# A change to a kernel

A Trainium2 kernel in raw Bass. Each change is traced through the code before it is run; then its result is given, and at the end why.

## The inputs

The reference program's inputs, by name, type and shape:

~~~text
L0_attn_a_x: float32 [4, 512, 128]
L0_attn_a_random_phases: float32 [128]
L0_attn_a_W_mag: float32 [128, 128]
L0_attn_a_b_mag: float32 [128]
L0_attn_a_W_q: float32 [128, 128]
L0_attn_a_b_q: float32 [128]
L0_attn_a_ln_g: float32 [512]
L0_attn_a_ln_b: float32 [512]
L0_attn_a_W1: float32 [256, 512]
L0_attn_a_b1: float32 [256]
L0_attn_a_W2: float32 [128, 256]
L0_attn_a_b2: float32 [128]
L0_attn_b_Wq: float32 [128, 128]
L0_attn_b_bq: float32 [128]
L0_attn_b_Wk: float32 [128, 128]
L0_attn_b_bk: float32 [128]
L0_attn_b_Wv: float32 [128, 128]
L0_attn_b_bv: float32 [128]
L0_ffn_gate_w: float32 [16, 128]
L0_ffn_shared_wg: float32 [128, 256]
L0_ffn_shared_wu: float32 [128, 256]
L0_ffn_shared_wd: float32 [256, 128]
L0_ffn_exp_wg: float32 [16, 128, 128]
L0_ffn_exp_wu: float32 [16, 128, 128]
L0_ffn_exp_wd: float32 [16, 128, 128]
L1_attn_a_in_proj_w: float32 [4, 384, 128]
L1_attn_a_in_proj_b: float32 [4, 384]
L1_attn_a_out_w: float32 [4, 128, 128]
L1_attn_a_out_b: float32 [4, 128]
L1_attn_a_up_w: float32 [3, 128, 128]
L1_attn_a_up_b: float32 [3, 128]
L1_attn_b_ln1_g: float32 [128]
L1_attn_b_ln1_b: float32 [128]
L1_attn_b_ln2_g: float32 [128]
L1_attn_b_ln2_b: float32 [128]
L1_attn_b_att_time_mix: float32 [1, 1, 128]
L1_attn_b_att_combined_mix: float32 [1, 1, 128]
L1_attn_b_time_decay: float32 [128]
L1_attn_b_time_first: float32 [128]
L1_attn_b_Wk: float32 [128, 128]
L1_attn_b_Wv: float32 [128, 128]
L1_attn_b_Wr: float32 [128, 128]
L1_attn_b_Wo: float32 [128, 128]
L1_attn_b_ffn_time_mix: float32 [1, 1, 128]
L1_attn_b_ffn_combined_mix: float32 [1, 1, 128]
L1_attn_b_Fk: float32 [512, 128]
L1_attn_b_Fv: float32 [128, 512]
L1_attn_b_Fr: float32 [128, 128]
L1_ffn_gate_w: float32 [8, 128]
L1_ffn_w1: float32 [8, 352, 128]
L1_ffn_w3: float32 [8, 352, 128]
L1_ffn_w2: float32 [8, 128, 352]
~~~

## The kernel

This version passes the check below. Parts that the changes do not touch are left out, as marked.

~~~python
from contextlib import ExitStack
import numpy as np
import concourse.bass as bass
from concourse import mybir
F32 = mybir.dt.float32
F32R = mybir.dt.float32r
BF16 = mybir.dt.bfloat16
ACT = mybir.ActivationFunctionType
ALU = mybir.AluOpType
AX = mybir.AxisListType
P = 128
B = 4
S = 512
NT = B * S
CH = 512
NC = NT // CH
TILES = NT // P
HEADS = 16
HD = P // HEADS
# ... lines 20 to 27 left out
class Signal:
    def __init__(self, sem, step=1):
        self.sem, self.step, self.base = sem, step, CREDIT * step
    def at(self, n):
        return n * self.step + self.base
    def advance(self, n):
        self.base += n * self.step
class Chain:
    def __init__(self, eng, signal, it=0, per=0):
        self.eng, self.own, self.first, self.n = eng, signal, it * per, 0
    def link(self, ins):
        self.n += 1
        ins.then_inc(self.own.sem, 1)
        self.eng.wait_ge(self.own.sem, self.own.at(self.first + self.n))
class Kernel:
    def __init__(self, nc, args, stack):
        self.nc, self.args, self.stack = nc, args, stack
        self.counts = {}
        self.names = 0
    def sb(self, name, shape, dt=F32, stack=None):
        self.names += 1
        return (stack or self.stack).enter_context(self.nc.sbuf_tensor(f"{name}_{self.names}", shape, dt))
    def ps(self, name, shape, dt=F32, stack=None):
        self.names += 1
        return (stack or self.stack).enter_context(self.nc.psum_tensor(f"{name}_{self.names}", shape, dt))
    def scratch(self, name, shape):
        self.names += 1
        return self.nc.dram_tensor(f"{name}_{self.names}", shape, BF16).ap()
    def count_of(self, name):
        return self.counts[name]
SIGNALS = {
    "tensor": ["centred", "variance", "weights_turned", "gate_up", "routed_rows", "mlp_out", "magnitude_product", "angle_product", "context_mean", "hidden_product", "projection", "rotation", "values_turned", "peak_scores", "peaks_turned", "scores", "context_sums", "sums_spread", "level_product"],
# ... lines 60 to 66 stand in the diff
        for name in names:
            k.counts[name] = Signal(k.stack.enter_context(k.nc.semaphore(name)), 16 if owner == "dma" else 1)
    with k.nc.Block() as block:
        def opened(owner):
            def program(eng):
                for name in SIGNALS[owner]:
                    eng.sem_inc(k.counts[name].sem, k.counts[name].base)
            return program
        block.tensor(opened("tensor"))
# ... lines 76 to 78 left out
        block.sync(opened("dma"))
def layernorm(k, src, dst, gain=None, shift=None, also=None, routing=None, sigmoid_next=False):
    nc = k.nc
    centred, variance, squared, logs, rstd = (k.count_of(n) for n in ("centred", "variance", "squared", "logs", "rstd"))
    normed, step = k.count_of("normed"), k.count_of("dve_step")
    with ExitStack() as st:
# ... lines 85 to 88 left out
        with nc.Block() as block:
# ... lines 90 to 118 left out
            def _(dve):
                for c in range(NC):
                    cols = slice(c * CH, (c + 1) * CH)
                    dve.wait_ge(rstd.sem, rstd.at(c + 1))
                    dve.tensor_tensor(dst[:, cols], xc[:, c, :], rs[:, c, :], ALU.mult).then_inc(normed.sem, 1)
                for c in range(NC if gain is not None else 0):
                    cols = slice(c * CH, (c + 1) * CH)
                    dve.wait_ge(normed.sem, normed.at(c + 1))
                    dve.tensor_scalar(dst[:, cols], dst[:, cols], gain, shift, ALU.mult, ALU.add).then_inc(step.sem, 1)
                if also and "vector" in also:
                    also["vector"](dve)
            if also and "gpsimd" in also:
                block.gpsimd(also["gpsimd"])
            if also:
                block.sync(also["sync"])
# ... lines 134 to 142 stand in the diff
    width = 2 * 3 * P
    pieces = tiles // 2
    def part(n):
# ... lines 146 to 176 stand in the diff
    if alone:
        return {"gpsimd": both_parts, "sync": load}, done
    return {"scalar": round_high, "gpsimd": rest_of(0), "vector": rest_of(1), "sync": load}, done
def routed_mlp(k, x, logits, room, hi, lo, w_hi, w_lo, tiles, experts, top, rows, softmax):
    nc = k.nc
    turned, gate_up = k.count_of("weights_turned"), k.count_of("gate_up")
    rowsig, out_sum = k.count_of("routed_rows"), k.count_of("mlp_out")
    probs_ready, routed, step = k.count_of("gate_probs"), k.count_of("routed"), k.count_of("dve_step")
    x_high = k.count_of("x_high")
    silu, h_hi, h_lo, weighted, silu_up, residual = (k.count_of(n) for n in ("silu", "h_hi", "h_lo", "weighted", "silu_up", "residual"))
    wide = k.route_rows
    with ExitStack() as st:
# ... lines 189 to 196 left out
        with nc.Block() as block:
# ... lines 198 to 205 left out
            def _(act):
                if softmax:
                    act.wait_ge(k.count_of("silu_up").sem, k.count_of("silu_up").at(1))
# ... lines 209 to 211 left out
                for c in range(NC):
                    cols = slice(c * CH, (c + 1) * CH)
                    act.activation(hi[:, cols], x[:, cols], ACT.Copy).then_inc(x_high.sem, 1)
# ... lines 215 to 219 left out
            def _(dve):
# ... lines 221 to 224 left out
                if softmax:
                    chain.link(dve.tensor_reduce(peak[:, :], logits[:, :, :], AX.X, ALU.max))
                    dve.tensor_tensor(rest[:, :, :], logits[:, :, :], over(peak), ALU.subtract).then_inc(silu_up.sem, 1)
# ... lines 228 to 253 left out
                dve.tensor_tensor(split[:, :, 64:64 + experts], wts[:, :, :], split[:, :, 32:32 + experts], ALU.subtract).then_inc(routed.sem, 1)
# ... lines 255 to 271 left out
    with ExitStack() as st:
# ... lines 273 to 283 left out
        def number(i, half, j):
            m = half * tiles + j
            return i * (PAIR * tiles) + m, m % RING, m % 2
        with nc.Block() as block:
            @block.tensor
            def _(pe):
# ... lines 290 to 301 left out
                def down(i, half, j):
                    n, slot, _ = number(i, half, j)
# ... lines 304 to 333 left out
            def _(act):
                def gates(n, slot, bank):
                    act.wait_ge(gate_up.sem, gate_up.at(n + 1))
                    act.activation(sg[:, slot, :], g_ps[:, bank, :], ACT.Silu).then_inc(silu.sem, 1)
                def high(n, slot):
                    act.wait_ge(weighted.sem, weighted.at(n + 1))
                    act.activation(hh[:, slot, :], hw[:, slot, :], ACT.Copy).then_inc(h_hi.sem, 1)
# ... lines 341 to 351 left out
            def _(dve):
                def add(chunk, bank):
                    cols = bass.ts(chunk, CH)
                    dve.wait_ge(out_sum.sem, out_sum.at(chunk + 1))
                    dve.tensor_tensor(k.X[:, cols], k.X[:, cols], o_ps[:, bank, :], ALU.add).then_inc(residual.sem, 1)
                def pair(i, after):
                    for half, j, n, slot, bank in tiles_of(i):
                        dve.wait_ge(silu.sem, silu.at(n + 1))
                        dve.wait_ge(rowsig.sem, rowsig.at(n + 1))
                        dve.tensor_tensor(hw[:, slot, :], sg[:, slot, :], u_ps[:, bank, :], ALU.mult).then_inc(silu_up.sem, 1)
                        dve.wait_ge(silu_up.sem, silu_up.at(n + 1))
                        dve.tensor_tensor(hw[:, slot, :], hw[:, slot, :], r_ps[:, bank, :], ALU.mult).then_inc(weighted.sem, 1)
# ... lines 364 to 370 left out
            def _(pool):
                with pool.Fori(0, NC // PAIR) as i:
                    for half, j, n, slot, bank in tiles_of(i):
                        pool.wait_ge(h_hi.sem, h_hi.at(n + 1))
                        pool.tensor_tensor(hl[:, slot, :], hw[:, slot, :], hh[:, slot, :].bitcast(F32), ALU.subtract).then_inc(h_lo.sem, 1)
# ... lines 376 to 386 left out
    for part in TURN:
        chain.link(dve.scalar_tensor_tensor(out=angle, in0=turns, scalar=-part, in1=angle, op0=ALU.mult, op1=ALU.add))
    chain.link(dve.tensor_scalar(angle, angle, ALMOST_PI, -ALMOST_PI, ALU.min, ALU.max))
def phase_memory(k, x, mats, vec, positions, also):
    nc = k.nc
    sig = k.count_of
    with ExitStack() as st:
# ... lines 394 to 403 left out
        with ExitStack() as st2:
# ... lines 405 to 410 left out
            with nc.Block() as block:
# ... lines 412 to 418 left out
                def _(act):
# ... lines 420 to 424 left out
                    with act.Fori(0, B) as b:
                        act.wait_ge(sig("magnitude_product").sem, sig("magnitude_product").at(b + 1))
                        act.activation(mag[:, bass.ts(b, S)], m_ps[:, b, :], ACT.Sigmoid, bias=vec("b_mag")).then_inc(sig("sigmoids").sem, 1)
# ... lines 428 to 466 left out
                def _(pool):
                    pool.wait_ge(sig("sines").sem, sig("sines").at(3))
                    with pool.Fori(0, B) as b:
                        cols = bass.ts(b, S)
                        pool.wait_ge(sig("magnitudes").sem, sig("magnitudes").at(b + 1))
                        pool.tensor_tensor(wx[:, cols], mag[:, cols], x[:, cols], ALU.mult).then_inc(sig("pool_step").sem, 1)
                        pool.wait_ge(sig("pool_step").sem, sig("pool_step").at(b + 1))
# ... lines 474 to 530 left out
        with ExitStack() as st2:
# ... lines 532 to 538 left out
            with nc.Block() as block:
# ... lines 540 to 589 left out
                def _(dve):
                    def centre(b):
                        cols = slice(b * S, (b + 1) * S)
                        dve.wait_ge(sig("context_mean").sem, sig("context_mean").at(b + 1))
                        for f in range(4):
                            dve.tensor_tensor(context[:, f, cols], context[:, f, cols], mu[:, b % 2, :], ALU.subtract).then_inc(sig("context_centred").sem, 1)
# ... lines 596 to 620 left out
PARTS = 3
PAIRS = PARTS * PARTS
STACK = PAIRS * HD
HALF = HEADS // 2
GROUP = HALF // 2
# ... lines 626 to 633 left out
        self.x, self.ctx, self.seq, self.chunks, self.chunk, self.weight, self.bias = x, ctx, seq, chunks, chunk, weight, bias
        self.tile = min(P, seq)
        self.tokens = chunks * chunk
        self.after, self.first = None, 0
# ... lines 638 to 641 left out
class Unit:
    def __init__(self, level, c, half, looped=False):
        self.level, self.c, self.half, self.looped = level, c, half, looped
        self.number = (level.first + c) * 2 + half
        self.cols = bass.ts(c, level.chunk)
    def following(self, by):
        over, half = divmod(self.half + by, 2)
        c = self.c + over if over else self.c
        if self.looped or c < self.level.chunks:
            return Unit(self.level, c, half)
        return Unit(self.level.after, c - self.level.chunks, half) if self.level.after else None
def attention(k, levels, rope=None, residual=False):
    nc = k.nc
    sig = k.count_of
    per = PER
    for level, after in zip(levels, levels[1:]):
        level.after, after.first = after, level.first + level.chunks
    chunks = levels[-1].first + levels[-1].chunks
# ... lines 660 to 662 left out
    for level in levels:
        level.parts_dram = k.scratch("parts", [2, level.chunks * PARTS * HD, HEADS * level.chunk])
    with ExitStack() as st:
        for level in levels:
            level.values = k.sb("values", [P, level.chunks * per, P], stack=st)
            level.sums = k.sb("sums", [P, level.tokens], stack=st)
        queries = k.sb("queries", [P, 2, HALF * big], BF16, stack=st)
        keys = k.sb("keys", [P, 2, HALF * big], BF16, stack=st)
        spread = k.sb("spread", [P, 2 * per, VWIDE], F32R, stack=st)
        for level in levels:
            level.queries, level.keys = (a[:, :, 0:HALF * level.chunk].rearrange("p s (h t) -> p s h t", t=level.chunk) for a in (queries, keys))
        def columns(tile, slot, first, stride, width, bits=False):
            out = []
            for g in range(HALF // GROUP):
                at = g * GROUP * VCOLS + first
                a = spread[0:tile, slot, at:at + GROUP * stride]
                if bits:
# ... lines 680 to 685 stand in the diff
            vt = k.ps("vt", [P, 512], stack=st2)
            biased = k.sb("biased", [P, 3, big], stack=st2)
# ... lines 688 to 697 stand in the diff
                    def project(level, c, n):
                        chunk, tile = level.chunk, level.tile
                        for w in range(3):
                            pe.wait_ge(sig("projected").sem, sig("projected").at(n * 3 + w - 2))
                            pe.matmul(proj[:, w, 0:chunk], level.weight(w), level.x[:, bass.ts(c, chunk)], start=True, stop=True).then_inc(sig("projection").sem, 1)
                        if rope:
                            for w in range(2):
                                pe.wait_ge(sig("projected").sem, sig("projected").at(n * 3 + w + 1))
                                pe.wait_ge(sig("rotated").sem, sig("rotated").at(n))
                                pe.matmul(rot[:, w, 0:chunk], rope[0], biased[:, w, 0:chunk], start=True, stop=True).then_inc(sig("rotation").sem, 1)
# ... lines 708 to 712 left out
                    every_chunk(pe, project)
                @block.scalar
                def _(act):
                    def biases(level, c, n):
                        for w in range(3):
                            act.wait_ge(sig("projection").sem, sig("projection").at(n * 3 + w + 1))
                            if w < 2:
                                act.wait_ge(sig("biased_used").sem, sig("biased_used").at(n))
                            else:
                                act.wait_ge(sig("values_turned").sem, sig("values_turned").at(n))
                            act.activation(biased[:, w, 0:level.chunk], proj[:, w, 0:level.chunk], ACT.Identity, bias=level.bias(w)).then_inc(sig("projected").sem, 1)
                    every_chunk(act, biases)
                @block.vector
                def _(dve):
                    steps = 2 + (2 if rope else 0)
                    def parts(level, c, n):
                        chunk, tile = level.chunk, level.tile
# ... lines 730 to 732 left out
                        dve.wait_ge(sig("parts_made").sem, sig("parts_made").at(n))
                        if rope:
# ... lines 735 to 737 left out
                            dve.tensor_tensor(src, rot[:, :, 0:chunk], sines, ALU.mult).then_inc(sig("rotated").sem, 1)
                            dve.wait_ge(sig("rotated").sem, sig("rotated").at(n + 1))
                            chain.link(dve.tensor_tensor(src, src, rest, ALU.add))
                        at = [level.parts[:, c, i:2 * PARTS:PARTS, :] for i in range(PARTS)]
                        chain.link(dve.tensor_copy(at[0], src))
                        dve.tensor_tensor(rest, src, at[0], ALU.subtract).then_inc(sig("biased_used").sem, 1)
                        dve.wait_ge(sig("biased_used").sem, sig("biased_used").at(n + 1))
                        chain.link(dve.tensor_copy(at[1], rest))
                        dve.tensor_tensor(at[2], rest, at[1], ALU.subtract).then_inc(sig("parts_made").sem, 1)
                        assert chain.n == steps
                        dve.wait_ge(sig("values_turned").sem, sig("values_turned").at(n + 1))
                        dve.tensor_copy(level.values[0:tile, bass.ts(c, per), :], vt[0:tile, :].rearrange("p (t n) -> p t n", n=P)).then_inc(sig("values_kept").sem, 1)
                    every_chunk(dve, parts)
                    sig("dve_step").advance(chunks * steps)
                @block.gpsimd
                def _(pool):
                    chain = Chain(pool, sig("pool_step"))
                    chain.link(pool.memset(keys[64:P, :, :], 1.0))
                    for level in levels:
                        chain.link(pool.memset(level.sums[:, :], 1.0))
                    chain.link(pool.memset(spread[:, :, :].bitcast(F32), 0.0))
                    for ones in columns(P, slice(0, 2 * per), SUMS, VCOLS + 1, 1):
                        chain.link(pool.memset(ones.bitcast(F32), 1.0))
# ... lines 761 to 777 stand in the diff
            s_ps, m_ps, o_ps = banks[:, 0:4, :], banks[:, 4:6, :], banks[:, 6:8, :]
            peaks_as_rows = m_ps[0:PARTS * HALF, 0, :].bitcast(BF16)
            p_hi = k.sb("p_hi", [P, RINGS, 2, longest], F32R, stack=st2)
            p_lo = k.sb("p_lo", [P, RINGS, 2, longest], F32R, stack=st2)
            probs = k.sb("probs", [P, RINGS, 2, longest], stack=st2)
            unit_values = k.sb("unit_values", [P, per, HALF * HD], stack=st2)
            by_low = k.sb("by_low", [GROUP * HD, 2, big], stack=st2)
# ... lines 785 to 794 stand in the diff
            def first_bank(u, h):
                return 4 * (h % 2) if u == 0 else 4
            def on_pool(m, tile_):
                return tile_ == 1 or m in (0, 3, 5, 6)
            made = {"pool": [0], "dve": [0]}
            for m in range(HALVES):
                for who in made:
                    made[who].append(made[who][-1] + sum(on_pool(m, t) == (who == "pool") for t in range(2)))
            def units(eng, body):
                for level in levels:
                    if level.chunks > 1:
                        with eng.Fori(0, level.chunks - 1) as c:
                            for half in range(2):
# ... lines 808 to 814 stand in the diff
                after = unit.following(1)
                return (after, n + by - HALVES) if after else None
            def peak_blocks(unit, n):
                half_ = BLOCKS // 2
                if n < PEAKS_BY and unit.following(1):
                    return [(unit.following(1), half_ + b) for b in range(n * half_ // PEAKS_BY, (n + 1) * half_ // PEAKS_BY)]
                if n >= PEAKS_FROM and unit.following(2):
                    steps, n = HALVES - PEAKS_FROM, n - PEAKS_FROM
                    return [(unit.following(2), b) for b in range(n * half_ // steps, (n + 1) * half_ // steps)]
                return []
            with nc.Block() as block:
                @block.tensor
                def _(pe):
                    def stack_in(unit, group):
                        came = sig(f"stack_in_{unit.half * 2 + group}")
                        pe.wait_ge(came.sem, came.at((unit.number - unit.half + 2) * (DMAS // 2)))
                    def peak_scores(unit, block_):
                        h, t = divmod(block_, per)
                        g, slot, tile = unit.level, unit.half, unit.level.tile
                        pe.wait_ge(sig("peak_found").sem, sig("peak_found").at(unit.number * BLOCKS + block_ - 1))
                        if block_ % (BLOCKS // 2) == 0:
                            stack_in(unit, h // GROUP)
                        if block_ == 0:
                            pe.wait_ge(sig("peak_rows").sem, sig("peak_rows").at(unit.number))
                        pe.matmul(m_ps[0:tile, t % 2, 0:g.seq], g.queries[0:STACK, slot, h, t * tile:(t + 1) * tile],
                                  g.keys[0:STACK, slot, h, g.keys_of(t)], start=True, stop=True).then_inc(sig("peak_scores").sem, 1)
                    def first_peaks(u, h):
                        g, tile = start[u].level, start[u].level.tile
                        pe.wait_ge(sig("peak_found").sem, sig("peak_found").at((u * HALF + h - (1 - u)) * per))
# ... lines 844 to 851 left out
                    def peaks_turned(unit):
                        tile = unit.level.tile
                        pe.wait_ge(sig("peaks_split").sem, sig("peaks_split").at(unit.number + 1))
# ... lines 855 to 857 left out
                    def scores(unit, m):
                        g, slot, tile = unit.level, unit.half, unit.level.tile
                        if m == 0:
                            pe.wait_ge(sig("peaks_in").sem, sig("peaks_in").at(unit.number + 1))
                        pe.wait_ge(sig("probs").sem, sig("probs").at(unit.number * HALVES + m - 1))
# ... lines 863 to 865 left out
                        last.then_inc(sig("scores").sem, 1)
                    def context(unit, m, between):
                        g, u, tile = unit.level, unit.number, unit.level.tile
                        bank, first = divmod(m, BANK)
# ... lines 870 to 909 left out
                def _(act):
                    def peak_rows_kept(unit):
                        act.wait_ge(sig("peaks_turned").sem, sig("peaks_turned").at(unit.number + 1))
                        act.wait_ge(sig("peaks_out").sem, sig("peaks_out").at(unit.number))
                        act.activation(peak_rows[:, 0:unit.level.chunk], peaks_as_rows[:, 0:unit.level.chunk], ACT.Copy).then_inc(sig("peak_rows").sem, 1)
                    def exponentials(unit, m):
                        tile, seq = unit.level.tile, unit.level.seq
                        act.wait_ge(sig("context_sums").sem, sig("context_sums").at(unit.number * HALVES + m + 1 - RINGS))
                        act.wait_ge(sig("scores").sem, sig("scores").at(unit.number * HALVES + m + 1))
                        of = s_ps[0:tile, m % 2 * 2:m % 2 * 2 + 2, 0:seq]
                        act.activation(probs[0:tile, m % RINGS, :, 0:seq], of, ACT.Exp, scale=SOFTMAX_SCALE)
                        act.activation(p_hi[0:tile, m % RINGS, :, 0:seq], of, ACT.Exp, scale=SOFTMAX_SCALE).then_inc(sig("probs").sem, 1)
                    def kept(unit, bank):
                        u, chunk = unit.number, unit.level.chunk
                        at = (unit.half * 2 + bank) * 32
                        act.wait_ge(sig("context_kept").sem, sig("context_kept").at(u * 2 + bank - 1))
                        act.wait_ge(sig("context_sums").sem, sig("context_sums").at(u * HALVES + (bank + 1) * BANK))
                        act.activation(by_low[:, bank, 0:chunk], o_ps[LOW:SUMS, bank, 0:chunk], ACT.Copy).then_inc(sig("context_low").sem, 1)
                        act.activation(unit.level.sums[at:at + GROUP, unit.cols], o_ps[SUMS:VCOLS, bank, 0:chunk], ACT.Copy).then_inc(sig("sums_kept").sem, 1)
# ... lines 929 to 942 left out
                def _(dve):
                    steps = 4
                    def found(unit, block_):
                        h, t = divmod(block_, per)
                        tile = unit.level.tile
                        dve.wait_ge(sig("peak_scores").sem, sig("peak_scores").at(unit.number * BLOCKS + block_ + 1))
                        dve.tensor_reduce(peak[0:tile, t, h:h + 1], m_ps[0:tile, t % 2, 0:unit.level.seq], AX.X, ALU.max).then_inc(sig("peak_found").sem, 1)
                    def first_found(u, h):
                        tile = start[u].level.tile
                        dve.wait_ge(sig("peak_scores").sem, sig("peak_scores").at(u * BLOCKS + (h + 1) * per))
                        of = banks[0:tile, first_bank(u, h):first_bank(u, h) + per, 0:start[u].level.seq]
                        dve.tensor_reduce(peak[0:tile, :, h], of, AX.X, ALU.max).then_inc(sig("peak_found").sem, per)
                    def split(unit):
# ... lines 956 to 965 left out
                        dve.tensor_tensor(at[2], peak[0:tile, :, :], at[1], ALU.subtract).then_inc(sig("peaks_split").sem, 1)
                    def low(unit, m):
                        tile, seq = unit.level.tile, unit.level.seq
                        dve.wait_ge(sig("probs").sem, sig("probs").at(unit.number * HALVES + m + 1))
                        for t in range(2):
                            if not on_pool(m, t):
                                at = (slice(0, tile), m % RINGS, t, slice(0, seq))
                                dve.tensor_tensor(p_lo[at], probs[at], p_hi[at].bitcast(F32), ALU.subtract).then_inc(sig("probs_low").sem, 1)
                    def kept(unit, bank):
                        at = (unit.half * 2 + bank) * 32
                        dve.wait_ge(sig("context_low").sem, sig("context_low").at(unit.number * 2 + bank + 1))
# ... lines 977 to 1002 left out
                def _(pool):
                    def split_heads(a):
                        return [a[:, :, g * GROUP * HD:(g + 1) * GROUP * HD].rearrange("p t (h w) -> p t h w", w=HD) for g in range(HALF // GROUP)]
                    def values_spread(unit):
                        u, tile, half = unit.number, unit.level.tile, unit.half
                        pool.wait_ge(sig("context_sums").sem, sig("context_sums").at(u * HALVES - HALVES))
                        slot = slice(half * per, (half + 1) * per)
                        of = unit.level.values[0:tile, bass.ts(unit.c, per), half * HALF * HD:(half + 1) * HALF * HD]
                        pool.tensor_copy(unit_values[0:tile, :, :], of).then_inc(sig("pool_step").sem, 1)
                        for to, v in zip(columns(tile, slot, 0, VCOLS + HD, HD), split_heads(of)):
                            pool.tensor_copy(to, v).then_inc(sig("pool_step").sem, 1)
                        pool.wait_ge(sig("pool_step").sem, sig("pool_step").at(u * 3 + 3))
                        for to, v, hi in zip(columns(tile, slot, LOW, VCOLS + HD, HD), split_heads(unit_values[0:tile, :, :]), columns(tile, slot, 0, VCOLS + HD, HD, bits=True)):
                            last = pool.tensor_tensor(to, v, hi, ALU.subtract)
                        last.then_inc(sig("values_spread").sem, 1)
                    def work(unit):
                        tile, seq = unit.level.tile, unit.level.seq
                        for m in range(HALVES):
                            for t in range(2):
                                if on_pool(m, t):
                                    at = (slice(0, tile), m % RINGS, t, slice(0, seq))
                                    pool.wait_ge(sig("probs").sem, sig("probs").at(unit.number * HALVES + m + 1))
                                    pool.tensor_tensor(p_lo[at], probs[at], p_hi[at].bitcast(F32), ALU.subtract).then_inc(sig("probs_low_pool").sem, 1)
                            if m == BANK and unit.following(1):
                                values_spread(unit.following(1))
                    values_spread(start[0])
# ... lines 1029 to 1047 stand in the diff
                        sp.dma_start(peaks_dram[slot, :, 0:g.chunk], peak_rows[:, 0:g.chunk]).then_inc(sig("peaks_out").sem, 16)
# ... lines 1049 to 1063 stand in the diff
            for name, total in (("peak_found", n * BLOCKS), ("peak_scores", n * BLOCKS), ("peaks_split", n), ("peaks_turned", n), ("peak_rows", n),
                                ("peaks_out", n), ("peaks_in", n), ("scores", n * HALVES), ("probs", n * HALVES), ("context_sums", n * HALVES),
                                ("probs_low", n * made["dve"][-1]), ("probs_low_pool", n * made["pool"][-1]), ("context_low", 2 * n),
                                ("context_kept", 2 * n), ("sums_kept", 2 * n), ("values_spread", n), ("pool_step", 3 * n),
                                *[(f"stack_in_{s}", chunks * DMAS) for s in range(4)]):
                sig(name).advance(total)
        with ExitStack() as st2:
            per_row = k.ps("per_row", [P, chunks, 512], stack=st2)
            every = [(level, c, slice(c * level.chunk, (c + 1) * level.chunk)) for level in levels for c in range(level.chunks)]
            with nc.Block() as block:
                @block.tensor
                def _(pe):
                    for n, (level, c, cols) in enumerate(every):
                        pe.wait_ge(sig("rstd").sem, sig("rstd").at(n + 1))
                        pe.matmul(per_row[:, n, 0:level.chunk], k.head_rows[:, :], level.sums[:, cols], start=True, stop=True).then_inc(sig("sums_spread").sem, 1)
# ... lines 1079 to 1110 left out
    sig = k.count_of
    with ExitStack() as st:
        ps = k.ps("level_ps", [P, 4, 512], stack=st)
        level = [k.sb(f"level{l}", [P, NT >> l], stack=st) for l in range(LEVELS)]
# ... lines 1115 to 1169 left out
def mixed(dve, sig, out, x, coef, b):
# ... lines 1171 to 1173 left out
    dve.tensor_scalar(out[:, bass.ts(b, S)], x[:, bass.ts(b, S)], coef[:, 0:1], None, ALU.mult).then_inc(n.sem, 1)
# ... lines 1175 to 1183 left out
    chain.link(dve.scalar_tensor_tensor(out=coef[:, 1:2], in0=combined_mix, scalar=first_half, in1=coef[:, 1:2], op0=ALU.mult, op1=ALU.add))
    chain.link(dve.tensor_scalar(coef[:, 2:3], combined_mix, second_half, None, ALU.mult))
def time_mix(k, x, out, mats, vec):
    nc = k.nc
    sig = k.count_of
    with ExitStack() as st:
# ... lines 1190 to 1200 left out
        with nc.Block() as block:
# ... lines 1202 to 1216 left out
            def _(act):
# ... lines 1218 to 1222 left out
                for b in range(B):
                    cols = slice(b * S, (b + 1) * S)
                    act.wait_ge(sig("projection").sem, sig("projection").at(b * 3 + 3))
                    act.activation(val[:, cols], v_ps[:, b % 2, :], ACT.Copy).then_inc(sig("values_copied").sem, 1)
                    act.activation(gate[:, cols], r_ps[:, b % 2, :], ACT.Copy).then_inc(sig("values_copied").sem, 1)
# ... lines 1228 to 1282 left out
    sig = k.count_of
# ... lines 1284 to 1349 left out
MATS = {
# ... lines 1351 to 1359 left out
def build(nc, args):
    with ExitStack() as stack:
        k = Kernel(nc, args, stack)
        open_signals(k)
        sig = k.count_of
# ... lines 1365 to 1374 left out
        def mat(name):
            group = next(g for g, names in MATS.items() if name in names)
            return mats[group][:, MATS[group].index(name), :]
        def load_mats(group, st):
            mats[group] = k.sb(f"mats_{group}", [P, len(MATS[group]), P], stack=st)
            def load(sp):
                arrived = sig("mats_in")
                sp.dma_start(mats[group][:, :, :], args["mats_" + group]).then_inc(arrived.sem, 16)
                sp.wait_ge(arrived.sem, arrived.at(1))
# ... lines 1384 to 1389 left out
        with nc.Block() as block:
            @block.sync
            def _(sp):
                loads = [(k.X[:, :], args["x"]), (vecs[:, :], args["vecs"]), (mats["kept"][:, :, :], args["mats_kept"]), (k.head_rows[:, :], args["head_rows"]),
                         (gates[:, :], args["gates"]), (k.ident_bf[:, :], args["ident_bf"].bitcast(BF16))]
                for to, of in loads:
                    sp.dma_start(to, of).then_inc(sig("inputs_in").sem, 16)
                sp.wait_ge(sig("inputs_in").sem, sig("inputs_in").at(len(loads)))
                sig("inputs_in").advance(len(loads))
            @block.vector
            def _(dve):
                for to, value in ((k.mean_of, 1 / P), (k.mean_of_4, 1 / (4 * P)), (k.eps, EPS), (k.tiny, 1e-8), (k.half_pi, float(np.pi / 2))):
                    dve.memset(to[:, :], value)
        def layer_weights(st, tiles):
            hi = k.sb("w_hi", [P, tiles * 3 * P], F32R, stack=st)
            lo = k.sb("w_lo", [P, tiles * 3 * P], F32R, stack=st)
            rows = k.sb("rows", [P, tiles, P], BF16, stack=st)
# ... lines 1407 to 1413 stand in the diff
                also["sync"](sp)
                sp.wait_ge(sig("consts_in").sem, sig("consts_in").at(1))
                sig("consts_in").advance(1)
            return {**also, "sync": loads}, done
        def mlp(w, tiles, experts, top, gate, softmax):
            hi, lo, rows = w
            with ExitStack() as st:
                room = ExitStack()
# ... lines 1422 to 1426 left out
                routed_mlp(k, xn, logits, room, x_hi, x_lo, hi, lo, tiles, experts, top, rows, softmax)
        def table_in(to, of):
            def load(sp):
                arrived = sig("consts_in")
                sp.dma_start(to, of).then_inc(arrived.sem, 16)
                sp.wait_ge(arrived.sem, arrived.at(1))
# ... lines 1433 to 1455 left out
        with ExitStack() as st:
            layernorm(k, k.X, xn, also=load_mats("levels", st))
            contexts = [xn, *[k.sb(f"context{l}", [P, NT >> l], stack=st) for l in range(1, LEVELS)]]
            with ExitStack() as st2:
                coarse = {l: k.sb(f"coarse{l}", [P, NT >> l], stack=st2) for l in range(1, LEVELS)}
                sampled(k, xn[:, :], {l: c[:, :] for l, c in coarse.items()})
                levels = []
                for l in range(LEVELS):
                    seq = S >> l
                    chunk = min(CH, B * seq)
# ... lines 1466 to 1484 left out
        with nc.Block() as block:
            @block.sync
            def _(sp):
                sp.dma_start(args["out"], k.X[:, :]).then_inc(sig("out_stored").sem, 16)
                sp.wait_ge(sig("out_stored").sem, sig("out_stored").at(1))
# ... lines 1490 to 1514 left out
def laid_out(inputs):
# ... lines 1516 to 1546 left out
    def mlp(gate, up, down):
        n = gate.shape[1] // P
        parts = gate.reshape(P, n, P), up.reshape(P, n, P), down.reshape(n, P, P).transpose(1, 0, 2)
        return np.stack(parts, axis=2).reshape(P, n * 3 * P)
# ... lines 1551 to 1569 left out
~~~

## The check

Each version is built for the chip and then run in the instruction-level simulator with its race detector on. The run must end, and the outputs must be finite and agree with the reference within bounds. A version can fail by a data race, a semaphore race, a deadlock, NaN or inf, wrong values, a read of memory that it has not written, or a refusal by the build. The simulator fills memory that was never written with NaN and refuses most reads of bytes that still belong to an earlier tile.

## Change 1, to the kernel above

~~~diff
--- before.py
+++ after.py
@@ -60,7 +60,7 @@
     "scalar": ["squared", "weights_high", "logs", "rstd", "x_high", "gate_probs", "gate_exp", "silu", "h_hi", "sines", "sigmoids", "gelus", "projected", "values_copied", "peak_rows", "probs", "context_low", "sums_kept", "level_kept"],
     "vector": ["dve_step", "weights_low_odd", "normed", "routed", "weighted", "residual", "silu_up", "angles", "angle_reduced", "magnitudes", "magnitude_sum", "memories", "context_centred", "context_normed", "rotated", "values_kept", "parts_made", "biased_used", "peak_found", "peaks_split", "stacks_set", "upsampled", "mix_step", "mixed", "key_clamped", "averaged", "probs_low", "context_kept"],
     "gpsimd": ["pool_step", "weights_rounded", "weights_low_even", "h_lo", "probs_low_pool", "weighted_waves", "values_spread", "key_values", "gated"],
-    "dma": ["inputs_in", "weights_in_0", "weights_in_1", "weights_in_2", "weights_in_3", "consts_in", "mats_in", "out_stored", "parts_stored", "stack_in_0", "stack_in_1", "stack_in_2", "stack_in_3", "peaks_out", "peaks_in"],
+    "dma": ["inputs_in", "weights_in_0", "weights_in_1", "weights_in_2", "weights_in_3", "weights_in_4", "weights_in_5", "weights_in_6", "weights_in_7", "first_parts_stored", "consts_in", "mats_in", "out_stored", "parts_stored", "stack_in_0", "stack_in_1", "stack_in_2", "stack_in_3", "peaks_out", "peaks_in"],
 }
 def open_signals(k):
     for owner, names in SIGNALS.items():
@@ -134,9 +134,10 @@
         for s, n in ((centred, NC), (variance, NC), (squared, NC), (logs, NC), (rstd, NC), (normed, NC),
                      (step, NC if gain is not None else 0)):
             s.advance(n)
-RAW = 4
+RAW, RAW_ALONE = 8, 4
 def expert_loader(k, weights, tiles, hi, lo, alone=False):
-    weights_in = [k.count_of(f"weights_in_{n}") for n in range(RAW)]
+    buffers = RAW_ALONE if alone else RAW
+    weights_in = [k.count_of(f"weights_in_{n}") for n in range(buffers)]
     high, own_high = k.count_of("weights_high"), k.count_of("weights_rounded")
     low = k.count_of("weights_low_even"), k.count_of("weights_low_odd")
     raw = k.raw_weights
@@ -146,31 +147,31 @@
         return slice(n * width, (n + 1) * width)
     def round_high(act):
         for n in range(pieces):
-            arrived = weights_in[n % RAW]
-            act.wait_ge(arrived.sem, arrived.at(n // RAW + 1))
-            act.activation(hi[:, part(n)], raw[:, n % RAW, :], ACT.Copy).then_inc(high.sem, 1)
+            arrived = weights_in[n % buffers]
+            act.wait_ge(arrived.sem, arrived.at(n // buffers + 1))
+            act.activation(hi[:, part(n)], raw[:, n % buffers, :], ACT.Copy).then_inc(high.sem, 1)
     def rest_of(which):
         def program(eng):
             for n in range(which, pieces, 2):
                 eng.wait_ge(high.sem, high.at(n + 1))
-                eng.tensor_tensor(lo[:, part(n)], raw[:, n % RAW, :], hi[:, part(n)].bitcast(F32), ALU.subtract).then_inc(low[which].sem, 1)
+                eng.tensor_tensor(lo[:, part(n)], raw[:, n % buffers, :], hi[:, part(n)].bitcast(F32), ALU.subtract).then_inc(low[which].sem, 1)
         return program
     def both_parts(pool):
         for n in range(pieces):
-            arrived = weights_in[n % RAW]
-            pool.wait_ge(arrived.sem, arrived.at(n // RAW + 1))
-            pool.tensor_copy(hi[:, part(n)], raw[:, n % RAW, :]).then_inc(own_high.sem, 1)
+            arrived = weights_in[n % buffers]
+            pool.wait_ge(arrived.sem, arrived.at(n // buffers + 1))
+            pool.tensor_copy(hi[:, part(n)], raw[:, n % buffers, :]).then_inc(own_high.sem, 1)
             pool.wait_ge(own_high.sem, own_high.at(n + 1))
-            pool.tensor_tensor(lo[:, part(n)], raw[:, n % RAW, :], hi[:, part(n)].bitcast(F32), ALU.subtract).then_inc(low[0].sem, 1)
+            pool.tensor_tensor(lo[:, part(n)], raw[:, n % buffers, :], hi[:, part(n)].bitcast(F32), ALU.subtract).then_inc(low[0].sem, 1)
     def load(sp):
         for n in range(pieces):
-            if n >= RAW:
-                used, count = (low[0], n - RAW + 1) if alone else (low[n % 2], (n - RAW) // 2 + 1)
+            if n >= buffers:
+                used, count = (low[0], n - buffers + 1) if alone else (low[n % 2], (n - buffers) // 2 + 1)
                 sp.wait_ge(used.sem, used.at(count))
-            sp.dma_start(raw[:, n % RAW, :], weights[:, part(n)]).then_inc(weights_in[n % RAW].sem, 16)
+            sp.dma_start(raw[:, n % buffers, :], weights[:, part(n)]).then_inc(weights_in[n % buffers].sem, 16)
     def done():
-        for n in range(RAW):
-            weights_in[n].advance(len(range(n, pieces, RAW)))
+        for n in range(buffers):
+            weights_in[n].advance(len(range(n, pieces, buffers)))
         (own_high if alone else high).advance(pieces)
         low[0].advance(pieces if alone else len(range(0, pieces, 2)))
         low[1].advance(0 if alone else len(range(1, pieces, 2)))
@@ -680,6 +681,22 @@
                     a = a.bitcast(F32)
                 out.append(a.rearrange("p t (h w) -> p t h w", w=stride)[:, :, :, 0:width])
             return out
+        HALVES = 2 * HALF
+        BANK = HALVES // 2
+        DMAS = PARTS + 1
+        start = Unit(levels[0], 0, 0), Unit(levels[0], 0, 1)
+        def stack(sp, unit, group):
+            g, slot = unit.level, unit.half
+            came = sig(f"stack_in_{slot * 2 + group}")
+            heads = slice(group * GROUP, (group + 1) * GROUP)
+            first = (slot * HALF + group * GROUP) * g.chunk
+            cols = slice(first, first + GROUP * g.chunk)
+            every = PARTS * HD
+            for i in range(PARTS):
+                of = g.parts_dram[0, bass.ds((unit.c * PARTS + i) * HD, HD), cols]
+                sp.dma_start(g.queries[i * every:(i + 1) * every, slot, heads, :], of.unsqueeze(0).to_broadcast([PARTS, HD, GROUP * g.chunk])).then_inc(came.sem, 16)
+            of = g.parts_dram[1, bass.ds(unit.c * every, every), cols]
+            sp.dma_start(g.keys[0:STACK, slot, heads, :], of.unsqueeze(0).to_broadcast([PARTS, every, GROUP * g.chunk])).then_inc(came.sem, 16)
         with ExitStack() as st2:
             proj = k.ps("proj", [P, 3, 512], stack=st2)
             rot = k.ps("rot", [P, 2, 512], stack=st2)
@@ -688,10 +705,11 @@
             turned = k.sb("turned", [P, 2, big], stack=st2)
             for level in levels:
                 level.parts = k.sb("parts", [P, level.chunks, 2 * PARTS, level.chunk], BF16, stack=st2)
-            def every_chunk(eng, body):
+            def every_chunk(eng, body, after_first=False):
                 for level in levels:
-                    with eng.Fori(0, level.chunks) as c:
-                        body(level, c, level.first + c)
+                    first = 1 if after_first and level is levels[0] else 0
+                    with eng.Fori(0, level.chunks - first) as c:
+                        body(level, c + first, level.first + first + c)
             with nc.Block() as block:
                 @block.tensor
                 def _(pe):
@@ -761,17 +779,23 @@
                     sig("pool_step").advance(chain.n)
                 @block.sync
                 def _(sp):
-                    def store(level, c, n):
+                    def store(level, c, n, stored="parts_stored"):
                         sp.wait_ge(sig("parts_made").sem, sig("parts_made").at(n + 1))
                         for w in range(2):
                             for i in range(PARTS):
                                 to = level.parts_dram[w, bass.ds((c * PARTS + i) * HD, HD), :].rearrange("d (h t) -> h d t", t=level.chunk)
-                                sp.dma_start(to, level.parts[:, c, w * PARTS + i, :]).then_inc(sig("parts_stored").sem, 16)
-                    every_chunk(sp, store)
-                    sp.wait_ge(sig("parts_stored").sem, sig("parts_stored").at(2 * PARTS * chunks))
+                                sp.dma_start(to, level.parts[:, c, w * PARTS + i, :]).then_inc(sig(stored).sem, 16)
+                    store(levels[0], 0, 0, "first_parts_stored")
+                    every_chunk(sp, store, after_first=True)
+                    sp.wait_ge(sig("first_parts_stored").sem, sig("first_parts_stored").at(2 * PARTS))
+                    sp.wait_ge(sig("pool_step").sem, sig("pool_step").at(1))
+                    for unit in start:
+                        for group in range(2):
+                            stack(sp, unit, group)
+                    sp.wait_ge(sig("parts_stored").sem, sig("parts_stored").at(2 * PARTS * (chunks - 1)))
             for name, n in (("projection", 3 * chunks), ("projected", 3 * chunks), ("rotation", 2 * chunks if rope else 0),
                             ("rotated", chunks if rope else 0), ("values_turned", chunks), ("values_kept", chunks),
-                            ("parts_made", chunks), ("biased_used", chunks), ("parts_stored", 2 * PARTS * chunks)):
+                            ("parts_made", chunks), ("biased_used", chunks), ("parts_stored", 2 * PARTS * (chunks - 1)), ("first_parts_stored", 2 * PARTS)):
                 sig(name).advance(n)
         with ExitStack() as st2:
             banks = k.ps("banks", [P, 8, 512], stack=st2)
@@ -785,10 +809,7 @@
             peak = k.sb("peak", [P, per, HALF], stack=st2)
             peak_parts = k.sb("peak_parts", [P, per, PARTS * HALF], BF16, stack=st2)
             peak_rows = k.sb("peak_rows", [PARTS * HALF, big], BF16, stack=st2)
-            HALVES = 2 * HALF
-            BANK = HALVES // 2
             BLOCKS = per * HALF
-            DMAS = PARTS + 1
             LAG = 3
             PEAKS_FROM, PEAKS_BY = 10, 7
             ROWS_AT = 8
@@ -808,7 +829,6 @@
                                 body(Unit(level, c, half, looped=True))
                     for half in range(2):
                         body(Unit(level, level.chunks - 1, half))
-            start = Unit(levels[0], 0, 0), Unit(levels[0], 0, 1)
             def ahead(unit, n, by):
                 if n + by < HALVES:
                     return unit, n + by
@@ -1029,19 +1049,6 @@
                     units(pool, work)
                 @block.sync
                 def _(sp):
-                    def stack(unit, group):
-                        g, slot = unit.level, unit.half
-                        sp.wait_ge(sig("scores").sem, sig("scores").at(unit.number * HALVES - 2 * HALVES + (group + 1) * BANK))
-                        came = sig(f"stack_in_{slot * 2 + group}")
-                        heads = slice(group * GROUP, (group + 1) * GROUP)
-                        first = (slot * HALF + group * GROUP) * g.chunk
-                        cols = slice(first, first + GROUP * g.chunk)
-                        every = PARTS * HD
-                        for i in range(PARTS):
-                            of = g.parts_dram[0, bass.ds((unit.c * PARTS + i) * HD, HD), cols]
-                            sp.dma_start(g.queries[i * every:(i + 1) * every, slot, heads, :], of.unsqueeze(0).to_broadcast([PARTS, HD, GROUP * g.chunk])).then_inc(came.sem, 16)
-                        of = g.parts_dram[1, bass.ds(unit.c * every, every), cols]
-                        sp.dma_start(g.keys[0:STACK, slot, heads, :], of.unsqueeze(0).to_broadcast([PARTS, every, GROUP * g.chunk])).then_inc(came.sem, 16)
                     def peak_rows_in(unit):
                         g, slot = unit.level, unit.half
                         sp.wait_ge(sig("peak_rows").sem, sig("peak_rows").at(unit.number + 1))
@@ -1049,15 +1056,15 @@
                         sp.wait_ge(sig("peaks_out").sem, sig("peaks_out").at(unit.number + 1))
                         sp.dma_start(g.queries[STACK:STACK + PARTS, slot, :, :], peaks_dram[slot, :, 0:g.chunk].rearrange("(n h) t -> n h t", h=HALF)).then_inc(sig("peaks_in").sem, 16)
                     def work(unit):
-                        if unit.following(2):
-                            stack(unit.following(2), 0)
+                        def stack_over(group):
+                            unit_ = unit.following(2)
+                            if unit_:
+                                sp.wait_ge(sig("scores").sem, sig("scores").at(unit.number * HALVES + (group + 1) * BANK))
+                                stack(sp, unit_, group)
+                        stack_over(0)
                         if unit.following(1):
                             peak_rows_in(unit.following(1))
-                        if unit.following(2):
-                            stack(unit.following(2), 1)
-                    for unit in start:
-                        for group in range(2):
-                            stack(unit, group)
+                        stack_over(1)
                     peak_rows_in(start[0])
                     units(sp, work)
             n = 2 * chunks
@@ -1407,7 +1414,7 @@
             return hi, lo, rows
         def loader(st, w, tiles, name, alone=False):
             hi, lo, rows = w
-            k.raw_weights = k.sb("raw_weights", [P, RAW, 2 * 3 * P], stack=st)
+            k.raw_weights = k.sb("raw_weights", [P, RAW_ALONE if alone else RAW, 2 * 3 * P], stack=st)
             also, done = expert_loader(k, args[name], tiles, hi, lo, alone)
             def loads(sp):
                 sp.dma_start(rows[:, :, :], args[name + "_rows"].bitcast(BF16)).then_inc(sig("consts_in").sem, 16)
~~~

### Trace

1. The hunks, in order.
- SIGNALS: adds semaphores `weights_in_4` to `weights_in_7` and `first_parts_stored`.
- `expert_loader`: ring depth becomes `buffers`, 8 or 4 (`alone`), in every slot index and wait count.
- attention top: `HALVES`, `BANK`, `DMAS`, `start` and `stack` move up; `stack` loses its `scores` wait.
- `every_chunk`: gains `after_first`, starting level 0 at chunk 1.
- Projection block, sync: chunk 0 is stored on its own semaphore, then the start stacks load `queries` and `keys`, gated on `pool_step`; the totals change.
- Second block: the start stacks go; `stack_over` carries the `scores` wait.
- `raw_weights`: 8 slots, or 4.

2. Semaphore names. The five new names sit in the "dma" list, so `open_signals` makes them with step 16 and `opened("dma")` raises each to its base. The printed lists hold about a hundred names, under the 256 on the core, of which some are reserved. Names and limit both hold.

3. Weight ring, `alone` false, buffers 8. Piece 0 goes to slot 0 and `weights_in_0`, awaited with `arrived.at(0 // 8 + 1)` = at(1). Piece 7 uses slot 7. Piece 8 reuses slot 0: the load waits `low[0]` at (8-8)//2+1 = 1, the subtract of piece 0, which itself waited for `high` of piece 0, so both readers of the slot are done. Piece 9 waits `low[1]` at 1, piece 1. Piece 10 waits `low[0]` at 2; the even subtracts are 0, 2, so the second is piece 2, the old owner of slot 2. For a last piece n, n-8 has n's parity, so the count stays right. With `alone`, buffers 4, piece 4 waits `low[0]` at 1, piece 0: as before.

4. Does `done` match? `weights_in[n].advance(len(range(n, pieces, buffers)))` counts exactly the DMAs on that slot, zero if pieces ≤ n. An `alone` load leaves slots 4 to 7 untouched and unadvanced. Consistent.

5. Space. One slot is 2*3*128*4 = 3072 bytes per partition; eight make 24 KiB against 12 KiB, a growth of 12 KiB. The allocations alive beside it are partly in left-out lines, so no total can be formed.

6. `every_chunk(sp, store, after_first=True)`. `layernorm`'s `NC` is 4; `levels[0].chunks` for the multilevel call is B*512/512 = 4, so the loop runs c = 0..2, storing chunks 1, 2, 3 with n+1 = 2, 3, 4. Later levels start at 0 with n = `level.first + c`. Store count: chunk 0 gives 2*3 = 6 on `first_parts_stored`, the rest 6*(chunks-1) on `parts_stored`. The final wait `2 * PARTS * (chunks - 1)` and both advances agree. The other callers (tensor, scalar, vector) keep the default and run all chunks.

7. Can the early stack read DRAM before it is stored? `stack` for `start` has c = 0 and reads rows `bass.ds((0 * 3 + i) * 8, 8)` of plane 0 and 24 rows of plane 1: the six regions chunk 0 stores. `first_parts_stored.at(6)` is the full 96 and no other DMA increments that semaphore, so all six have landed. Closed.

8. Can the early `keys` load collide with the memset? The pool program does `chain.link(pool.memset(keys[64:P, :, :], 1.0))` first. STACK = 9*8 = 72, so rows 64 to 71 are written by both. An order is needed, and the new line is `sp.wait_ge(sig("pool_step").sem, sig("pool_step").at(1))`. `queries` has no printed memset in that program.

9. What value is `at(1)`? `at` returns `n * self.step + self.base`, read when the Python line runs. In the pool program, `chain = Chain(pool, sig("pool_step"))` waits for base+1, base+2 and so on as it links. Its last statement, in the same function body, is `sig("pool_step").advance(chain.n)`, which raises `self.base` in place. The sync program stands after it in the same block.

10. The numbers. Call the base at the block's start b0. Links: the `keys` memset 1, one `sums` memset per level (L), the `spread` memset 1, then one per entry of `columns`, HALF // GROUP = 8 // 4 = 2. So chain.n = L + 4; for one level, 5. The pool takes the semaphore from b0 to b0+5. After `advance(5)` the base is b0+5, and sync's `at(1)` is b0+6. With the programs traced in written order, sync waits for a sixth increment when the block makes five.

11. Could the sync program be traced before the pool one? The printed code registers sync last in every block. `dve_step` is likewise advanced inside the vector program, but no printed sync line reads that counter, so the older lines do not test the point. Only an out-of-order tracing would rescue the wait; nothing printed suggests one.

12. Could another increment supply b0+6? In this block only the pool's `Chain` increments `pool_step`. The next source is `values_spread(start[0])` in the following block. Blocks must join: `inputs_in` is awaited by `sp` alone, yet other engines use `k.X` in later blocks, and the `parts_stored` wait at the end of this sync program protects later users the same way. The pool thus stays behind this block's end, which sync never reaches. Sync waits for ever, on every schedule.

13. Second block, briefly. The old wait for `unit.following(2)` was `(number+2)*HALVES - 2*HALVES + (group+1)*BANK`, equal to the new `number*HALVES + (group+1)*BANK`. For the start units the old target was ≤ 0 relative to base, so dropping it loses nothing. `stack_in` for unit 0 expects at(2*2) = 4 DMAs, and each `stack` issues 3+1 = 4. The early loads add to the same base, advanced only after the second block. `HALVES`, `BANK`, `DMAS` and `start` are defined before use, and `level.after` is set above.

14. Weighing. The weight ring, store split and `stack_over` hold. The `pool_step` wait evaluates against a base already advanced by chain.n, giving a target one above what the block can supply: certain whenever programs are traced in written order. The 12 KiB growth is the only rival and cannot be totalled. The forecast is a deadlock in the first attention projection block.

Verdict before the run: it deadlocks (chance of passing: 7 in 100).

### Result

The version deadlocked.

~~~text
DeadlockException: Deadlock detected!
simulate(): machine quiescent with 5 timeline(s) still parked — deadlock:
  Core 0: PL waits for SP, SP waits for PL.
  The program has branches, so an instruction said to be still to come may never run.
  Core 0: PL is stuck at I-3414 (EventSemaphore, just before kernel.py:1031): barrier_Pool_Activation_PE_DVE_SP_gather (Sem96) is 3 and must be >= 4. SP I-3411 (Drain, just before kernel.py:1055) would add 1, but comes 17 instructions after I-3383, where SP is stuck; 92 more instructions would add to it.
  Core 0: SP is stuck at I-3383 (DMACopy, kernel.py:697): pool_step (Sem166) is 55 and must be >= 56. PL I-5758 (TensorCopy, kernel.py:1031) would add 1, but comes 3 instructions after I-3414, where PL is stuck; 61 more instructions would add to it.
  Core 0: PE is stuck at I-3408 (EventSemaphore, just before kernel.py:869): barrier_Pool_Activation_PE_DVE_SP_release (Sem97) is 0 and must be >= 1. PL I-3415 (EventSemaphore, just before kernel.py:1031) would add 4, but comes 1 instruction after I-3414, where PL is stuck; 23 more instructions would add to it.
  Core 0: ACT is stuck at I-3406 (EventSemaphore, just before kernel.py:934): barrier_Pool_Activation_PE_DVE_SP_release (Sem97) is 0 and must be >= 1. PL I-3415 (EventSemaphore, just before kernel.py:1031) would add 4, but comes 1 instruction after I-3414, where PL is stuck; 23 more instructions would add to it.
  ... the rest is left out
~~~

## Trying a fix

Steps 9 to 12 found it. Sem166 `pool_step` is 55, the advanced base after every memset; `at(1)` asks for 56, which only I-5758 behind the barrier supplies. Capturing `at(1)` before the block keeps the early gate on the `keys` memset alone.

~~~diff
--- before.py
+++ after.py
@@ -706,4 +706,5 @@
             for level in levels:
                 level.parts = k.sb("parts", [P, level.chunks, 2 * PARTS, level.chunk], BF16, stack=st2)
+            keys_set = sig("pool_step").at(1)
             def every_chunk(eng, body, after_first=False):
                 for level in levels:
@@ -789,5 +790,5 @@
                     every_chunk(sp, store, after_first=True)
                     sp.wait_ge(sig("first_parts_stored").sem, sig("first_parts_stored").at(2 * PARTS))
-                    sp.wait_ge(sig("pool_step").sem, sig("pool_step").at(1))
+                    sp.wait_ge(sig("pool_step").sem, keys_set)
                     for unit in start:
                         for group in range(2):
~~~

The captured target is the old base plus one, reached by the first link, the `keys` memset. Each later pool increment follows a wait on the earlier one, so the partial count is sound. No space or count changes. The start stacks touch only chunk 0 rows and four DMAs per semaphore still match. The remaining risk is a fault in the second block that the deadlock hid; its waits recount correctly, so a pass is likely. Chance of passing: 88 in 100.

The patched version passed the check.

The run confirms that the captured target ends the deadlock and that the rest of the change passes the check; the patched version was not run on a chip. The patch cures the fault: it adds no order beyond the first memset and gives up nothing. The cause's "which only I-5758 behind the barrier supplies" is false: the message adds "61 more instructions would add to it". The try's "its waits recount correctly" can stand only for the printed waits of the second block, because part of that block is left out.

## Why change 1 failed

The rule comes from the code: `at` reads `self.base` when its line is traced, and `advance` raises it in place, so `at(1)` names this block's first increment only where it is taken before the advance. Before the change no sync line there read `pool_step`; the loads of `keys` stood in the following block, behind the join. A chip would wait for ever too, because the target is a constant in the program; not run.

The trace in hindsight. The forecast was right, and by the real cause; steps 9 and 10 decided it. The result settles step 11's doubt about tracing order, and bears out step 12's inference that the blocks join: the message shows the pool stuck at a barrier. Step 5 left the space open; the failing version reached the simulator, so the build accepted it. Step 6's value of `levels[0].chunks` concerns a call partly left out, and the verdict does not rest on it. One statement is false: step 11 says that the printed code registers sync last in every block, but the input block in `build` registers its sync program before its vector program. The forecast does not rest on it, because in this block the sync program does stand after the pool program. The patched version's pass agrees with step 13's reading of the second block.

To carry over. When a change adds a wait on a counter whose base the code advances at trace time, compute the target with the base as it stands when that line is traced, and compare it with the count that the semaphore can reach while that engine waits.
